# A change to a kernel

A Trainium2 kernel in raw Bass. Each change is traced through the code before it is run; then its result is given, and at the end why.

## The inputs

From the reference program:

~~~python
kernel_name = 'mk_gnn_preln_d1_gnn_r8_5a9f36'
_drawn_inputs = setup_inputs
def setup_inputs(seed: int=0):
    np.random.seed(seed)
    _w = jnp.asarray
    def _rec_inputs():
        import jax
        import jax.numpy as jnp
        _gk = jax.random.key(seed)
        x = -0.000202 + 1 * jax.random.normal(jax.random.fold_in(_gk, 1), (6250, 64), jnp.float32)
        src = jax.random.randint(jax.random.fold_in(_gk, 2), (200000,), 0, 6250, jnp.int32)
        dst = jax.random.randint(jax.random.fold_in(_gk, 3), (200000,), 0, 6250, jnp.int32)
        _o = jnp.argsort(dst, stable=True)
        src = src[_o]
        dst = dst[_o]
        return (x, src, dst)
    x, src, dst = _rec_inputs()
    def _L0_gnn_setup():
        import jax, jax.numpy as jnp
        import numpy as np
        N_NODES = 12500
        N_EDGES = 200000
        D = 64
        def _ngcf_conv(x, W1, W2, src, dst, n_nodes):
            ones = jnp.ones(src.shape[0], dtype=x.dtype)
            deg_out = jnp.clip(jax.ops.segment_sum(ones, src, num_segments=n_nodes), 1.0)
            deg_in = jnp.clip(jax.ops.segment_sum(ones, dst, num_segments=n_nodes), 1.0)
            norm = jax.lax.rsqrt(deg_out[src] * deg_in[dst])
            h_src = x[src]
            h_dst = x[dst]
            msg = (h_src @ W1 + h_src * h_dst @ W2) * norm[:, None]
            agg = jax.ops.segment_sum(msg, dst, num_segments=n_nodes)
            return x @ W1 + agg
        key = jax.random.key(seed)
        ks = jax.random.split(key, 8)
        s = 1.0 / np.sqrt(D)
        return {'x': jax.random.normal(ks[0], (N_NODES, D), dtype=jnp.float32), 'edge_src': jax.random.randint(ks[1], (N_EDGES,), 0, N_NODES, dtype=jnp.int32), 'edge_dst': jax.random.randint(ks[2], (N_EDGES,), 0, N_NODES, dtype=jnp.int32), 'W1_1': jax.random.normal(ks[3], (D, D), dtype=jnp.float32) * s, 'W2_1': jax.random.normal(ks[4], (D, D), dtype=jnp.float32) * s, 'W1_2': jax.random.normal(ks[5], (D, D), dtype=jnp.float32) * s, 'W2_2': jax.random.normal(ks[6], (D, D), dtype=jnp.float32) * s}
    _L0_gnn_all = _L0_gnn_setup()
    _L0_gnn_in = {k: v for k, v in _L0_gnn_all.items() if k in ('W1_1', 'W2_1', 'W1_2', 'W2_2')}
    del _L0_gnn_all
    return {'x': x, 'src': src, 'dst': dst, 'L0_gnn_W1_1': _L0_gnn_in['W1_1'], 'L0_gnn_W2_1': _L0_gnn_in['W2_1'], 'L0_gnn_W1_2': _L0_gnn_in['W1_2'], 'L0_gnn_W2_2': _L0_gnn_in['W2_2']}
def setup_inputs(seed=0):
    import zlib
    import numpy as np
    out = dict(_drawn_inputs(seed))
    spreads = {}
    factors = {}
    for name, (base, spread) in spreads.items():
        noise = np.random.default_rng([zlib.crc32(name.encode()), seed]).standard_normal(out[name].shape)
        drawn = base * np.exp(spread * noise) if base else spread * noise
        out[name] = jnp.asarray(drawn.astype(out[name].dtype))
    for name, factor in factors.items():
        out[name] = (out[name] * factor).astype(out[name].dtype)
    return out
~~~

## The kernel

This version passes the check below. Parts that the changes do not touch are left out, as marked.

~~~python
from contextlib import ExitStack
import numpy as np
import concourse.bass as bass
from concourse import mybir
ACT = mybir.ActivationFunctionType
ALU = mybir.AluOpType
AX = mybir.AxisListType
BF16 = mybir.dt.bfloat16
FP16 = mybir.dt.float16
FP8 = mybir.dt.float8e4
FP8E5 = mybir.dt.float8e5
F32 = mybir.dt.float32
I16 = mybir.dt.int16
I32 = mybir.dt.int32
U8 = mybir.dt.uint8
N, E, F = 6250, 200000, 64
T = 49
NP = T * 128
HC = 1584
D = 3
CH = T + 1
W = 2088
GW = 168
GD = GW * D
NG = 13
# ... lines 26 to 32 stand in the diff
CHUNKS = E // CHUNK
EP = 205056
FAR = 1 << 20
KM = 8192
A_ONE = 512.0
# ... lines 38 to 40 left out
UW = 24
BW = 8
UB = UW // BW
RES = NG - 1 - NB
# ... lines 45 to 50 left out
PARTS = ((3, 5), (5, 8), (8, 11), (11, 14), (14, 17), (0, 3))
NPART = len(PARTS)
def group_windows(g):
    return min(GW, W - g * GW)
def tiles_done(g):
    return T if g == NG - 1 else GD * (g + 1) // 128
def host_arrays(x, src, dst, w11, w21, w12, w22):
# ... lines 58 to 68 left out
    xt = np.zeros((F, NP), x.dtype)
# ... lines 70 to 76 left out
C_ID, C_Q = 0, 128
# ... lines 78 to 80 left out
def constants():
# ... lines 82 to 85 left out
    c[:, C_G:C_G + NG] = GD * np.arange(NG)
    return c
class Count:
    def __init__(self, sem):
        self.sem, self.n = sem, 0
    def up(self, instruction):
        instruction.then_inc(self.sem, 1)
        self.n += 1
        return self.n
SEQ = list(range(RES, NG - 1)) + list(range(RES)) + [NG - 1]
ORDER = [(1, g) for g in range(NG)] + [(2, g) for g in SEQ]
# ... lines 97 to 102 stand in the diff
SEGMENTS += [(tiles_done(g - 1), tiles_done(g)) for g in range(NG - 3, NG)]
NF1 = len(FIRST_PIECES)
NF2 = len(SEGMENTS)
def features_at(layer, t):
    pieces = FIRST_PIECES if layer == 1 else SEGMENTS
    return 1 + next(i for i, (a, b) in enumerate(pieces) if a <= t < b) + (NF1 if layer == 2 else 0)
def row_tiles(g):
    return (0 if g == 0 else tiles_done(g - 1)), tiles_done(g)
def out_n(g):
    return min(group_windows(g) * D, N - g * GD)
# ... lines 113 to 131 left out
def parts_for(g, k0, k1):
    last = g * GW + k1 * UW - 1
# ... lines 134 to 138 left out
def build(nc, sd, dl, lasts, srch, xr, xt, w, cst, out):
    ctx = ExitStack()
    def sb(name, shape, dt):
        return ctx.enter_context(nc.sbuf_tensor(name, shape, dt))
    def sem(name):
        return ctx.enter_context(nc.semaphore(name))
    def scratch(name, shape, dt):
        return nc.dram_tensor(name, shape, dt, kind="Internal").ap()
# ... lines 147 to 150 left out
    first_dram = scratch("first_dram", [WP, 1], I32)
# ... lines 152 to 156 left out
    H0_BANK = {len(H0_AT) + j: b for j, b in enumerate((6, 3, 4, 5, 2))}
    RING = 3
    C = sb("C", [128, C_END], F32)
    wt = sb("wt", [128, 2 * F], F32)
# ... lines 161 to 170 stand in the diff
    S = sb("S", [128, 4 * NP + 4 * CH * LAST], FP8)
    hT = S[:, 0:4 * NP].bitcast(F32)
    AL = S[:, 4 * NP:4 * NP + 4 * CH * LAST]
    OH_BYTES = 2 * UW * (128 + 2 * CH) + PIECE * R8 * 4 + 2 * 2 * UW * R8 * 2 + 12 * WP
    OH = sb("OH", [128, OH_BYTES], FP8)
    oh_at = [0]
    def take_oh(n, dt, size):
        v = OH[:, oh_at[0]:oh_at[0] + n * size].bitcast(dt)
        oh_at[0] += n * size
        assert oh_at[0] <= OH_BYTES
        return v
    oh_lo = take_oh(2 * UW * 64, I16, 2).rearrange("p (b x) -> p b x", b=2)
    oh_hi = take_oh(2 * UW * CH, BF16, 2).rearrange("p (b x) -> p b x", b=2)
# ... lines 184 to 193 stand in the diff
    rows = sb("rows", [128, T, F], F32)
    sm = sb("sm", [128, 1408], F32)
    i1 = sb("i1", [128, 2, WG], I32)
    row = sb("row", [1, 132], F32)
    xi = sb("xi", [128, 6], I32)
    sd8 = sb("sd8", [128, 2], I32)
    io = sb("io", [128, GD], FP16)
    ring = sb("ring", [128, RING, UB * CH], F32)
    xoh = sb("xoh", [128, 2, GD], FP16)
    xg = sb("xg", [128, 2, 2 * F], FP16)
# ... lines 204 to 231 left out
    def bank(b, n=1):
        return PS[:, 512 * b:512 * (b + n)]
# ... lines 234 to 253 left out
    part16 = lay(3 * PT3, I16, 2).rearrange("p (k x) -> p k x", k=3)
    part_q = lay(2 * PT3, BF16, 2).rearrange("p (k x) -> p k x", k=2)
    keys = AL[0:1, 0:4 * WP].bitcast(F32)
    idf = C[:, C_ID:C_ID + 128]
# ... lines 258 to 264 left out
    gs_16 = g_sd.bitcast(I16).rearrange("p (w n c) -> p w n c", n=XS, c=4)[:, :, 0:128, 0]
    s_last, s_cst, s_idf, s_w, s_x = (sem(f"s_{x}") for x in ("last", "cst", "idf", "w", "x"))
# ... lines 267 to 277 stand in the diff
    v_own, v_oh, v_tab, v_part, v_neg, v_diag = (sem(f"v_{x}") for x in ("own", "oh", "tab", "part", "neg", "diag"))
    v_idx = [sem(f"v_idx{i}") for i in range(2)]
    v_sub, v_var, v_rn, v_norm, v_idb = (sem(f"v_{x}") for x in ("sub", "var", "rn", "norm", "idb"))
    v_key, v_top, v_w8, v_e8, v_off, v_x8 = (sem(f"v_{x}") for x in ("key", "top", "w8", "e8", "off", "x8"))
    v_degi, v_dinv, v_dego, v_dro = (sem(f"v_{x}") for x in ("degi", "dinv", "dego", "dro"))
    v_rows, v_gq, v_xoh, v_t, v_m, v_u, v_o = (sem(f"v_{x}") for x in ("rows", "gq", "xoh", "t", "m", "u", "o"))
    v_gm, v_two, v_sc, v_chk, v_sort, v_bad, v_flag = (
        sem(f"v_{x}") for x in ("gm", "two", "sc", "chk", "sort", "bad", "flag"))
    a_in, a_part, a_chunk, a_below, a_v = (sem(f"a_{x}") for x in ("in", "part", "chunk", "below", "v"))
    a_sq, a_root, a_tr, a_h0, a_h, a_a, a_gq = (sem(f"a_{x}") for x in ("sq", "root", "tr", "h0", "h", "a", "gq"))
    a_y, a_e, a_g = (sem(f"a_{x}") for x in ("y", "e", "g"))
    p_tr, p_v, p_h0, p_a, p_h, p_l = (sem(f"p_{x}") for x in ("tr", "v", "h0", "a", "h", "l"))
    p_half, p_e, p_g, p_sc, p_flag = (sem(f"p_{x}") for x in ("half", "e", "g", "sc", "flag"))
    ended = sem("ended")
# ... lines 292 to 303 left out
    def sums(u):
        return (bank(UB * (u % 2), UB).rearrange("p (b x) -> p b x", b=UB)[:, :, 0:CH * (BW + 1)]
# ... lines 306 to 309 left out
    def acc(i):
        return bank(i % 3)
    def acc_nodes(i, p0, p1):
        return acc(i)[p0:p1, 0:D * group_windows(ORDER[i][1])].rearrange("p (j w) -> p w j", j=D)
    def by_window(x):
        return x.rearrange("p (w j) -> p w j", j=D)
# ... lines 316 to 336 stand in the diff
                        gqs[layer][:, t0:t1, :]).then_inc(signal, 16)
        def spill(g):
            e.wait_ge(a_a, LAST_OF[g] + 1)
            e.dma_start(a_dram[g], a_buf(g).bitcast(I32)).then_inc(s_aw[g % NB], 16)
        def reload(i, half):
            layer, g = ORDER[i + NB]
            e.wait_ge(p_half, 2 * i + half + 1)
# ... lines 344 to 346 left out
                else:
                    e.wait_ge(s_aw[g % NB], 64)
# ... lines 349 to 358 stand in the diff
        e.dma_start(C[:, 0:C_Q], cst[:, 0:C_Q]).then_inc(s_idf, 16)
        e.dma_start(wt[:, :], w).then_inc(s_w, 16)
# ... lines 361 to 373 left out
        e.dma_start(dinv_dram.rearrange("a (w q j) -> (a q) w j", w=WG, j=D),
                    r_i.rearrange("p (w j) -> p w j", j=D)).then_inc(s_dv, 16)
# ... lines 376 to 379 left out
                                  ap=[[1, 8], [0, 128 // 8], [1, 1]])).then_inc(s_key[4], 16)
        for g in MADE[6:9]:
# ... lines 382 to 389 stand in the diff
        e.dma_start(dst_i[:, 0:1564], bass.AP(tensor=dl.tensor, offset=0, ap=[[1563, 128], [1, 1564]])).then_inc(s_dst, 16)
        for i in range(NG):
# ... lines 392 to 418 stand in the diff
               allow_small_or_imprecise_dtypes=True).then_inc(g_cst, 1)
        e.iota(i8[:, 2 * R8:], [[1, R8]], base=0, channel_multiplier=0, allow_small_or_imprecise_dtypes=True).then_inc(g_cst, 1)
        e.iota(io[:, :].rearrange("p (j w) -> p j w", j=D), [[1, D], [D, GW]], base=0, channel_multiplier=0, allow_small_or_imprecise_dtypes=True).then_inc(g_cst, 1)
        def gather(k, p):
            table, to = ((dl, chunks), (sd, g_sd3))[k]
# ... lines 424 to 429 left out
            w0, w1 = PARTS[p]
# ... lines 431 to 450 left out
        e.wait_ge(s_gt[0], 16)
        e.indirect_dma_start(xg[:, 0, :], None, g_dram[0],
                             bass.IndirectOffsetOnAxis(ap=sd8[:, 0:1], axis=0)).then_inc(g_xg, 16)
        e.wait_ge(s_gt[2], 16)
        e.wait_ge(s_gt[1], 16)
        e.indirect_dma_start(xg[:, 1, :], None, g_dram[1],
                             bass.IndirectOffsetOnAxis(ap=sd8[:, 0:1], axis=0)).then_inc(g_xg, 16)
    def vector(e):
        own = Count(v_own)
        def then(instruction):
# ... lines 461 to 468 stand in the diff
            e.wait_ge(last, 1)
        def first_chunks():
# ... lines 471 to 476 left out
        def first_edges():
            w0, w1 = PARTS[0]
            w_ = slice(w0, w1)
            e.wait_ge(g_row[0][0], 16 * (w1 - w0))
# ... lines 481 to 494 left out
        def make_keys(p):
            w0, w1 = PARTS[p]
# ... lines 497 to 502 left out
            if p:
                e.wait_ge(a_part, 3 * p)
            own.up(e.tensor_scalar(part16[:, 0, 0:n * 128], s_, 4, 7, ALU.logical_shift_right, ALU.bitwise_and))
            own.up(e.tensor_scalar(part16[:, 1, 0:n * 128], s_, 7, None, ALU.logical_shift_right))
            e.tensor_scalar(part16[:, 2, 0:n * 128], s_, 1, 7, ALU.logical_shift_right, ALU.bitwise_and).then_inc(v_part, 1)
# ... lines 508 to 535 left out
        def low_factors(g, k0, k1):
            w0, n = g * GW + k0 * UW, (k1 - k0) * UW
            shape = [128, n, R8, 2]
# ... lines 539 to 544 left out
        def high_one_hots(u):
            g, k = UNITS[u]
            w0 = g * GW + k * UW
# ... lines 548 to 550 left out
            e.tensor_tensor(hi_unit(u)[:, :, 0:T, :],
                            il2.unsqueeze(1).to_broadcast([128, UW // 2, T, 2]),
                            hi_t[:, w0:w0 + UW].rearrange("p (w c) -> p w c", c=2).unsqueeze(2)
                            .to_broadcast([128, UW // 2, T, 2]), ALU.is_equal).then_inc(v_oh, 1)
        def low_one_hots(u, first):
            n0 = (UNITS[u][1] - first) * UW
            job = job_of(u)
            v0 = JOBS[job].index(u) * UW * R8
            e.wait_ge(a_v, job + 1)
            e.tensor_tensor(oh_lo[:, u % 2, :].rearrange("p (w a b c) -> p w a b c", a=R8, b=R8 // 2, c=2),
# ... lines 561 to 563 left out
                            .to_broadcast([128, UW, R8, R8 // 2, 2]), ALU.mult).then_inc(v_oh, 1)
# ... lines 565 to 579 left out
        def extra_windows():
# ... lines 581 to 584 left out
            e.tensor_scalar(w8, q8, 1.0 / D, 0.25, ALU.mult, ALU.add).then_inc(v_w8, 1)
        def extra_edges():
# ... lines 587 to 590 left out
            then(e.tensor_scalar(late, rel8, float(D), float(FAR), ALU.is_ge, ALU.mult))
            own.up(e.tensor_copy(lo8, lo8i))
            own.up(e.tensor_copy(hi8, hi8i))
            own.up(e.tensor_scalar(ok8, rel8, float(D), None, ALU.is_lt))
            then(e.tensor_tensor(dst8, sd8[:, 1:2], late, ALU.add))
# ... lines 596 to 607 stand in the diff
        first_chunks()
        e.tensor_scalar(negative_q, q3, -1.0, None, ALU.mult).then_inc(v_neg, 1)
        next_chunks(1)
        e.wait_ge(s_x, 16)
        norm_mean(0)
        first_edges()
        norm_mean(1)
        next_chunks(2)
# ... lines 616 to 631 stand in the diff
        for u in range(NU):
            g, k = UNITS[u]
            for p in range(1, NPART):
# ... lines 635 to 682 left out
        def scaled_rows(i):
            t0, t1 = FIRST_PIECES[i]
# ... lines 685 to 687 left out
        def low_half(layer, i):
            t0, t1 = (FIRST_PIECES if layer == 1 else SEGMENTS)[i]
            e.wait_ge(a_gq, i + 1 + (NF1 if layer == 2 else 0))
            e.scalar_tensor_tensor(gqs[layer][:, t0:t1, F:2 * F], rows[:, t0:t1, :], G1S if layer == 1 else s2,
                                   gqs[layer][:, t0:t1, 0:F], ALU.mult, ALU.subtract).then_inc(v_gq, 1)
        def extra_one_hot(i):
            g = ORDER[i][1]
# ... lines 695 to 701 stand in the diff
                            io[:, :].rearrange("p (j w) -> p j w", j=D)[:, :, 0:n // D], off8[:, g:g + 1], 1.0 / A_ONE,
                            ALU.is_equal, ALU.mult).then_inc(v_xoh, 1)
        def check_entries(g):
            n = 4 * group_windows(g)
# ... lines 706 to 713 left out
        def scale(i):
            layer, g = ORDER[i]
            n, b = group_windows(g) * D, i % 2
            h, T_, U_ = hT[:, g * GD:g * GD + n], Yt[:, b, 0:n], Ut[:, b, 0:n]
# ... lines 718 to 726 stand in the diff
            if i == 0:
                e.wait_ge(a_h0, 13)
            if i == NG:
                e.wait_ge(a_e, NG)
            e.tensor_tensor(U_[0:F], T_[0:F], h[0:F], ALU.add).then_inc(v_u, 1)
            e.tensor_tensor(U_[F:128], T_[0:F], h[0:F], ALU.mult).then_inc(v_u, 1)
# ... lines 733 to 740 left out
        def second_scale():
            unit_ = float(1 << 23)
            e.wait_ge(p_sc, 1)
            then(e.tensor_reduce(rf[:, 0:1], bank(6)[0:1, 0:128], AX.X, ALU.max))
# ... lines 745 to 749 left out
            e.tensor_copy(s2, bank(6)[:, 128:129]).then_inc(v_sc, 1)
            e.tensor_copy(inv, bank(6)[:, 129:130]).then_inc(v_sc, 1)
# ... lines 752 to 760 stand in the diff
            e.wait_ge(v_sort, 1)
            own.up(e.tensor_reduce(worst, checks, AX.X, ALU.max))
# ... lines 763 to 820 left out
    def scalar(e):
        def square(k):
            t0, t1 = HALVES[k]
            e.wait_ge(v_sub, k + 1)
            e.activation(xsq[:, t0:t1, :], xc[:, t0:t1, :], ACT.Square).then_inc(a_sq, 1)
        def square_root(v, n):
            e.activation(tmp[:, 0:n], v, ACT.Sqrt).then_inc(a_root, 1)
        def chunk_signs(p):
            w0, w1 = PARTS[p]
# ... lines 830 to 833 left out
            for j in range(w0, w1):
                made = e.activation(signs[:, j - w0, 0:CHUNKS], l_i, ACT.Sign, bias=near_q[:, j:j + 1], accum_out=below[0][:, j:j + 1])
            made.then_inc(a_chunk, 1)
        def edge_signs(p):
            w0, w1 = PARTS[p]
# ... lines 839 to 844 left out
            e.wait_ge(g_row[0][p], 16 * (w1 - w0))
            for j in range(w0, w1):
                made = e.activation(signs[:, j - w0, :], chunks[:, slot(p, j), :], ACT.Sign, bias=near_q[:, j:j + 1], accum_out=below[1][:, j:j + 1])
            made.then_inc(a_below, 1)
        def key_inputs(p):
            w0, w1 = PARTS[p]
# ... lines 851 to 858 left out
            e.activation(s16[:, 0:n * 128].rearrange("p (w n) -> p w n", n=128), gs_16[:, s0:s0 + n, :], ACT.Copy)
            for j in range(n):
                made = e.activation(rel[:, j * XS:(j + 1) * XS], gs[:, s0 + j, :, 1], ACT.Relu, bias=negative_q[:, w0 + j:w0 + j + 1])
            made.then_inc(a_in, 1)
        def key_parts(p):
            w0, w1 = PARTS[p]
            n = (w1 - w0) * 128
            e.wait_ge(v_part, p + 1)
# ... lines 867 to 874 stand in the diff
            from_ = bank(6).bitcast(BF16)
            e.wait_ge(p_tr, p + 1)
            e.activation(hi_t[:, w0 * 128:w1 * 128], from_[:, 512:512 + n], ACT.Copy).then_inc(a_tr, 1)
# ... lines 878 to 888 stand in the diff
            e.wait_ge(p_h0, job + 1)
            e.activation(hT[0:F, t0 * 128:(t0 + n) * 128], bank(H0_BANK.get(job, 6))[0:F, 0:n * 128], ACT.Copy).then_inc(a_h0, 1)
        def evict(u):
# ... lines 892 to 895 left out
            e.activation(ring[:, u % RING, :].rearrange("p (b s) -> p b s", b=UB), sums(u)[:, :, BW, :], ACT.Copy,
                         scale=BYTE).then_inc(a_h, 1)
            if k == 0 and stores_before(g):
                e.wait_ge(s_aw[g % NB], 16 * stores_before(g))
            e.activation(a_words(g)[:, :, k * UW:(k + 1) * UW].rearrange("p s (b w) -> p b s w", b=UB),
                         sums(u)[:, :, 0:BW, :].rearrange("p b x s -> p b s x"), ACT.Copy, scale=BYTE).then_inc(a_a, 1)
# ... lines 902 to 935 left out
        def high_half(layer, i):
# ... lines 937 to 942 left out
            e.activation(gqs[layer][:, t0:t1, 0:F], rows[:, t0:t1, :], ACT.Copy,
                         scale=G1S if layer == 1 else s2).then_inc(a_gq, 1)
        def second_part(i):
# ... lines 946 to 950 left out
            e.activation(by_window(Yt[0:F, b, 0:n]), acc_nodes(i, F, 128), ACT.Copy,
                         scale=A_ONE / G1S if layer == 1 else inv[F:128]).then_inc(a_y, 1)
        def relu(g):
            n = group_windows(g) * D
            e.wait_ge(p_e, g + 1)
            e.activation(hT[0:F, g * GD:g * GD + n], proj(g)[0:F, 0:n], ACT.Relu).then_inc(a_e, 1)
# ... lines 957 to 1000 left out
    def tensor(e):
        def table_transposes(p):
            n = PARTS[p][1] - PARTS[p][0]
            to = bank(6).bitcast(BF16)
            if p:
                e.wait_ge(a_tr, 2 * p)
                e.wait_ge(a_v, jobs_by(KEYS_AT[p]))
            else:
                e.wait_ge(v_idb, 1)
            e.wait_ge(a_part, 3 * p + 1)
            for k in range(2):
                for j in range(n):
                    made = e.transpose(to[:, 512 * k + 128 * j:512 * k + 128 * (j + 1)], part_q[:, k, 128 * j:128 * (j + 1)], idb[:, :])
            made.then_inc(p_tr, 1)
        def spread_weights(job):
            u = JOBS[job][0] - 2
            parts = parts_for(*(UNITS[JOBS[job][-1]][0], UNITS[JOBS[job][-1]][1], UNITS[JOBS[job][-1]][1] + 1))
# ... lines 1018 to 1024 stand in the diff
            if u > H0_AT[0]:
                e.wait_ge(a_h0, len([x for x in H0_AT if x <= u]))
            pieces = runs(job)
# ... lines 1028 to 1042 stand in the diff
            if job == 0:
                e.wait_ge(v_norm, 2)
                e.wait_ge(a_tr, 2 * NPART)
            elif H0_BANK.get(job, 6) == 6:
                e.wait_ge(a_h0, job)
            if job in H0_BANK:
                e.wait_ge(a_v, NJ)
                e.wait_ge(a_a, NU if H0_BANK[job] < 3 else NU - 1)
            else:
                e.wait_ge(a_v, jobs_by(H0_AT[job]))
            for j in range(min(4, T - t0)):
                made = e.transpose(bank(H0_BANK.get(job, 6))[0:F, j * 128:(j + 1) * 128], rows[:, t0 + j, :], idf)
            made.then_inc(p_h0, 1)
        def extra_sources():
            e.wait_ge(v_x8, 2)
            e.matmul(bank(7)[:, 0:T], lhsT=x_lo, rhs=x_hi, start=False, stop=False,
                     skip_group_check=True).then_inc(p_h, 1)
        def count_sources(u):
            e.wait_ge(a_h, u + 1)
            e.matmul(bank(7)[:, 0:UB * CH], lhsT=idf, rhs=ring[:, u % RING, :], start=u == 0, stop=u == NU - 1,
                     skip_group_check=True).then_inc(p_h, 1)
        def windows(u):
# ... lines 1065 to 1068 left out
            for j in range(UW):
                x = j % BW
                to = sums(u)[:, j // BW, x::BW - x, :]
                made = e.matmul(to, lhsT=oh_lo[:, u % 2, j * 64:(j + 1) * 64].bitcast(FP8E5),
                                rhs=hi[:, j // 2, :, j % 2].unsqueeze(1).to_broadcast([128, 2, CH]),
                                start=x == 0, stop=x == BW - 1, skip_group_check=True)
            made.then_inc(p_a, 1)
# ... lines 1076 to 1078 left out
        for u in range(NU):
# ... lines 1080 to 1084 left out
            if u in H0_AT:
                h0_transposes(H0_AT.index(u))
            if u == 1:
                e.wait_ge(s_idf, 16)
            windows(u)
            if u:
                count_sources(u - 1)
        extra_sources()
# ... lines 1093 to 1098 stand in the diff
            if a == 0:
                if i == 0:
                    e.wait_ge(a_a, NU)
                if i >= 3:
                    e.wait_ge(v_t, i - 2)
            for s in range(a, b):
                for half in range(2):
                    if s == ROWS[half][0]:
                        if layer == 1 and NB <= g < NG - 1:
                            e.wait_ge(s_ar[g % NB][half], 16 * (g // NB))
                        if layer == 2 and g < RES:
                            e.wait_ge(s_ar[g % NB][half], 16 * (RES // NB + g // NB + 1))
                piece = features_at(layer, s)
                if i in (0, NG) and (s == 0 or features_at(layer, s - 1) != piece):
                    e.wait_ge(v_gq, piece)
                made = e.matmul(acc(i)[:, 0:n], lhsT=gqs[layer][:, s, :], rhs=a_bytes(g, s), start=s == 0, stop=False)
                if s in (HALVES[0][1] - 1, T - 1):
                    made.then_inc(p_half, 1)
# ... lines 1117 to 1135 left out
        def transpose_rows(g):
# ... lines 1137 to 1140 left out
            for t in range(t0, t1):
                made = e.transpose(bank(5)[:, (t - t0) * F:(t - t0 + 1) * F], hT[0:F, t * 128:(t + 1) * 128],
                                   C[0:F, C_ID:C_ID + F])
            made.then_inc(p_g, 1)
        def largest():
            e.wait_ge(v_gm, 1)
            e.transpose(bank(6)[0:1, 0:128], gm, idf).then_inc(p_sc, 1)
# ... lines 1148 to 1155 stand in the diff
        aggregate_extra(1)
        aggregate(2, 8, 26)
        project(0)
        aggregate(2, 26, 38)
        project(1)
        aggregate(2, 38, T)
        aggregate_extra(2)
        aggregate(3, 0, 4)
        transpose_rows(0)
        aggregate(3, 4, 14)
# ... lines 1166 to 1208 left out
        for i in range(NG + 3, 2 * NG - 1):
            aggregate(i, 0, 24)
            if i == NG + 6:
                e.wait_ge(v_bad, 1)
                e.matmul(bank(7)[0:1, 0:2], lhsT=bad[:, 2:3], rhs=bad[:, 0:4:3], start=True, stop=True).then_inc(p_flag, 1)
# ... lines 1214 to 1220 left out
    s_slow, s_back, z_v, z_sub, z_sq, z_var, z_root, z_deg = (
        sem(x) for x in ("s_slow", "s_back", "z_v", "z_sub", "z_sq", "z_var", "z_root", "z_deg"))
    z_near, z_uv, z_done, z_src = sem("z_near"), sem("z_uv"), sem("z_done"), sem("z_src")
    s_feat, s_edge, s_xout = sem("s_feat"), sem("s_edge"), sem("s_xout")
    t_vg, t_vp, t_pv, t_vv = (sem(x) for x in ("t_vg", "t_vp", "t_pv", "t_vv"))
    g_msg = [sem(f"g_msg{i}") for i in range(2)]
# ... lines 1227 to 1245 left out
    NF = PT * FB
# ... lines 1247 to 1251 left out
    def slow_sync(e):
# ... lines 1253 to 1255 left out
        for layer in (1, 2):
# ... lines 1257 to 1259 left out
        e.dma_start(xout, xt).then_inc(s_xout, 16)
# ... lines 1261 to 1264 left out
        for layer in (1, 2):
# ... lines 1266 to 1270 left out
    def slow_scalar(e):
        for k, (t0, t1) in enumerate(HALVES):
            e.wait_ge(z_sub, k + 1)
            e.activation(xsq_s[:, t0:t1, :], xc[:, t0:t1, :], ACT.Square).then_inc(z_sq, 1)
# ... lines 1275 to 1280 left out
    def slow_tensor(e):
        def sums_of(start, stop):
            for b in range(T // PT):
                made = e.matmul(bank(b)[:, 0:NF], lhsT=soh, rhs=near[:, b * NF:(b + 1) * NF], start=start, stop=stop)
            return made
        e.wait_ge(z_src, 1)
        e.matmul(bank(0)[:, 0:T], lhsT=soh, rhs=shi, start=True, stop=False).then_inc(t_pv, 1)
        with e.Fori(0, HC) as c:
            take(e, t_vp, 2)
            e.matmul(bank(0)[:, 0:T], lhsT=soh, rhs=shi, start=False, stop=False).then_inc(t_pv, 1)
        take(e, t_vp)
        e.matmul(bank(0)[:, 0:T], lhsT=soh, rhs=shi, start=False, stop=True).then_inc(t_pv, 1)
        for layer in (1, 2):
# ... lines 1294 to 1302 left out
            with e.Fori(0, T) as t:
                take(e, t_vp)
                e.transpose(bank(7)[:, 0:128], uvc, idf).then_inc(t_pv, 1)
# ... lines 1306 to 1309 left out
    def slow_vector(e):
        def then(instruction):
            instruction.then_inc(t_vv, 1)
            take(e, t_vv)
# ... lines 1314 to 1342 left out
        with e.Fori(0, HC) as c:
            e.tensor_scalar(soh, il[:, :], dlo[:, bass.ds(c, 1)], None, ALU.is_equal).then_inc(t_vp, 1)
            e.tensor_scalar(shi, il[:, 0:T], dhi[:, bass.ds(c, 1)], None, ALU.is_equal).then_inc(t_vp, 1)
# ... lines 1346 to 1348 left out
        e.tensor_scalar(deg_o, bank(0)[:, 0:T], 1.0, None, ALU.max).then_inc(z_deg, 1)
# ... lines 1350 to 1355 left out
        for layer in (1, 2):
# ... lines 1357 to 1363 left out
            with e.Fori(0, HC) as c:
                e.tensor_copy(cidx, sidx[:, bass.ds(c, 1)]).then_inc(t_vg, 1)
                e.tensor_scalar(soh, il[:, :], dlo[:, bass.ds(c, 1)], None, ALU.is_equal).then_inc(t_vp, 1)
                e.tensor_scalar(shi, il[:, 0:T], dhi[:, bass.ds(c, 1)], None, ALU.is_equal).then_inc(t_vv, 1)
                take(e, t_vv)
                e.wait_ge(g_msg[layer - 1], c * 16 + 16)
                e.tensor_tensor(near3, msg.unsqueeze(1).to_broadcast([128, T, FB]),
                                shi.unsqueeze(2).to_broadcast([128, T, FB]), ALU.mult).then_inc(t_vp, 1)
# ... lines 1372 to 1374 left out
            for b in range(T // PT):
                e.tensor_copy(agg[:, b * NF:(b + 1) * NF], bank(b)[:, 0:NF]).then_inc(t_vv, 1)
# ... lines 1377 to 1387 left out
            with e.Fori(0, T) as t:
                e.tensor_copy(uvc, uv[:, bass.ds(t, 1), :].rearrange("p a f -> p (a f)")).then_inc(t_vp, 1)
                take(e, t_pv)
                e.tensor_copy(uvt, bank(7)[:, 0:128]).then_inc(t_vp, 1)
                take(e, t_pv)
                if layer == 1:
                    to = rows[:, bass.ds(t, 1), :].rearrange("p a f -> p (a f)")
                    e.tensor_scalar(to, layer_out(1), 0.0, None, ALU.max).then_inc(t_vp, 1)
                else:
                    to = xout[:, bass.ds(t * 128, 128)]
# ... lines 1398 to 1409 stand in the diff
    with ctx, nc.Block() as block:
        @block.vector
        def _(e):
            both_ways(e, vector, slow_vector)
        @block.scalar
        def _(e):
            both_ways(e, scalar, slow_scalar)
        @block.tensor
        def _(e):
            both_ways(e, tensor, slow_tensor)
        @block.gpsimd
        def _(e):
# ... lines 1422 to 1428 stand in the diff
    nc = _bacc.Bacc("TRN2", target_bir_lowering=False, num_devices=1)
    arrays = host_arrays(x, src, dst, L0_gnn_W1_1, L0_gnn_W2_1, L0_gnn_W1_2, L0_gnn_W2_2)
    arrays = {f"in_{k}_dram": v for k, v in arrays.items()}
    args = [nc.dram_tensor(k, v.shape, mybir.dt.from_np(v.dtype), kind="ExternalInput").ap() for k, v in arrays.items()]
# ... lines 1433 to 1436 left out
~~~

## The check

Each version is built for the chip and then run in the instruction-level simulator with its race detector on. The run must end, and the outputs must be finite and agree with the reference within bounds. A version can fail by a data race, a semaphore race, a deadlock, NaN or inf, wrong values, a read of memory that it has not written, or a refusal by the build. The simulator fills memory that was never written with NaN and refuses most reads of bytes that still belong to an earlier tile.

## Change 1, to the kernel above

~~~diff
--- before.py
+++ after.py
@@ -26,7 +26,7 @@
 WG = 17
 WP = WG * 128
 R8 = 8
-BIG = 32768.0
+BIG = 131072.0
 BYTE = 256.0
 SLOTS, XS = 128, 144
 CHUNK = 500
@@ -97,6 +97,7 @@
 AT = {x: i for i, x in enumerate(ORDER)}
 KNOWN = tiles_done(NG - 4)
 ROWS = ((0, 25), (25, CH))
+ND, NX = 4, 6
 HALVES = ((0, 25), (25, T))
 FIRST_PIECES = [(0, 2), (2, 8), (8, 16), (16, 28), (28, T)]
 SEGMENTS = [(t, min(t + 8, KNOWN)) for t in range(0, KNOWN, 8)]
@@ -161,10 +162,11 @@
     il = sb("il", [128, 128], BF16)
     i8 = sb("i8", [128, 3 * R8], BF16)
     ih = sb("ih", [128, 2 * T], BF16)
-    idb, idn = (sb(x, [128, 128], BF16) for x in ("idb", "idn"))
-    diag_k = sb("diag_k", [128, 128 * R8], BF16)
-    ones_r = sb("ones_r", [1, 128], BF16)
-    square_r = sb("square_r", [1, R8], BF16)
+    idb = sb("idb", [128, 128], BF16)
+    diag_1, diag_2 = (sb(x, [128, 128 * R8], BF16) for x in ("diag_1", "diag_2"))
+    powers = sb("powers", [128, 2 * R8], I16)
+    ip = sb("ip", [128, 1], F32)
+    minus_big = sb("minus_big", [128, 1], F32)
     AW = 4 * CH * GW
     AB = sb("AB", [128, NB * AW], FP8)
     LAST = group_windows(NG - 1)
@@ -184,10 +186,12 @@
     u_lo = take_oh(PIECE * R8 * 2, BF16, 2)
     v_lo = take_oh(2 * 2 * UW * R8, BF16, 2).rearrange("p (j x) -> p j x", j=2)
     a_t = take_oh(2 * WP, BF16, 2)
-    hi_t, b_q, b2_q, val_q = (take_oh(WP, BF16, 2) for _ in range(4))
+    hi_t, p1_q, p2_q, val_q = (take_oh(WP, BF16, 2) for _ in range(4))
     oh_at[0] = 0
     gqs = {i: take_oh(T * 2 * F, FP16, 2).rearrange("p (t f) -> p t f", f=2 * F) for i in (1, 2)}
-    dinv, Yt, Ut, xo = (take_oh(2 * GD, F32, 4).rearrange("p (b d) -> p b d", b=2) for _ in range(4))
+    dinv = take_oh(ND * GD, F32, 4).rearrange("p (b d) -> p b d", b=ND)
+    Yt, Ut = (take_oh(2 * GD, F32, 4).rearrange("p (b d) -> p b d", b=2) for _ in range(2))
+    xo = OH[:, 0:NX * 4 * GD].bitcast(F32).rearrange("p (b d) -> p b d", b=NX)
     g2_bytes = OH[:, T * 4 * F:2 * T * 4 * F]
     dst_i = g2_bytes[:, 0:4 * HC].bitcast(I32)
     not_sorted = g2_bytes[:, 4 * HC:6 * HC].bitcast(BF16)
@@ -267,11 +271,11 @@
     s_dst, s_dv = sem("s_dst"), sem("s_dv")
     s_key = [sem(f"s_key{i}") for i in range(5)]
     s_gt = [sem(f"s_gt{i}") for i in range(3)]
-    s_dinv = [sem(f"s_dinv{i}") for i in range(2)]
-    s_xt = [sem(f"s_xt{i}") for i in range(2)]
+    s_dinv = [sem(f"s_dinv{i}") for i in range(ND)]
+    s_xt = [sem(f"s_xt{i}") for i in range(NX)]
     s_aw = [sem(f"s_aw{i}") for i in range(NB)]
     s_ar = [[sem(f"s_ar{i}{h}") for h in range(2)] for i in range(NB)]
-    s_out = [sem(f"s_out{i}") for i in range(2)]
+    s_out = [sem(f"s_out{i}") for i in range(NX)]
     g_cst, g_xg = sem("g_cst"), sem("g_xg")
     g_row = [[sem(f"g_row{i}{j}") for j in range(NPART)] for i in range(2)]
     g_x8 = [sem(f"g_x8{i}") for i in range(2)]
@@ -316,21 +320,24 @@
     def proj(i):
         return bank(3 + i % 2)
     def sync(e):
-        def load_group(i):
+        def load_roots(i):
             layer, g = ORDER[i]
-            n, b = group_windows(g) * D, i % 2
+            n, b = group_windows(g) * D, i % ND
             if i == 0:
                 e.wait_ge(s_dv, 16)
                 e.wait_ge(v_oh, 2 * NU)
-            if i >= 2:
-                e.wait_ge(v_m, i - 1)
+            if i >= ND:
+                e.wait_ge(v_m, i - ND + 1)
             e.dma_start(dinv[0:F, b, 0:n], dinv_dram[:, g * GD:g * GD + n].to_broadcast([F, n])).then_inc(s_dinv[b], 16)
-            if layer == 2:
-                k = i - NG
-                if k >= 2:
-                    e.wait_ge(s_out[k % 2], 16 * (k // 2))
-                mo = out_n(g)
-                e.dma_start(xo[0:F, b, 0:mo], xt[:, g * GD:g * GD + mo]).then_inc(s_xt[b], 16)
+        def load_input(k):
+            g, b = SEQ[k], k % NX
+            if k == 0:
+                e.wait_ge(s_gt[0], 16)
+                e.wait_ge(p_half, 2 * NG)
+            if k >= NX:
+                e.wait_ge(s_out[b], 16 * (k // NX))
+            mo = out_n(g)
+            e.dma_start(xo[0:F, b, 0:mo], xt[:, g * GD:g * GD + mo]).then_inc(s_xt[b], 16)
         def keep_features(layer, t0, t1, signal):
             e.wait_ge(v_gq, features_at(layer, t1 - 1))
             e.dma_start(g_dram[layer - 1].rearrange("(t p) f -> p t f", p=128)[:, t0:t1, :],
@@ -349,10 +356,9 @@
             c_ = slice(GW * ROWS[half][0], GW * ROWS[half][1])
             e.dma_start(a_buf(g).bitcast(I32)[:, c_], a_dram[g][:, c_]).then_inc(s_ar[g % NB][half], 16)
         def store(g):
-            i = AT[2, g]
-            b, k, mo = i % 2, i - NG, out_n(g)
+            k, mo = SEQ.index(g), out_n(g)
             e.wait_ge(v_o, k + 1)
-            e.dma_start(out[:, g * GD:g * GD + mo], xo[0:F, b, 0:mo]).then_inc(s_out[k % 2], 16)
+            e.dma_start(out[:, g * GD:g * GD + mo], xo[0:F, k % NX, 0:mo]).then_inc(s_out[k % NX], 16)
         e.dma_start(l_i, lasts.to_broadcast([128, CHUNKS])).then_inc(s_last, 16)
         e.dma_start(C[:, C_Q:C_END], cst[:, C_Q:C_END]).then_inc(s_cst, 16)
         e.dma_start(rows_flat, xr).then_inc(s_x, 16)
@@ -382,8 +388,8 @@
             spill(g)
         spill(0)
         spill(1)
-        load_group(0)
-        load_group(1)
+        for i in range(ND):
+            load_roots(i)
         spill(2)
         keep_features(1, 0, T, s_gt[0])
         e.wait_ge(p_a, NU)
@@ -392,27 +398,36 @@
             if i + NB < NG - 1:
                 reload(i, 0)
                 reload(i, 1)
-            if i + 2 < NG:
-                load_group(i + 2)
+            if i < NG - 2:
+                load_roots(i + ND)
         keep_features(2, 0, tiles_done(NG - 2), s_gt[2])
+        load_roots(NG - 2 + ND)
         keep_features(2, tiles_done(NG - 2), T, s_gt[1])
-        load_group(NG)
-        load_group(NG + 1)
+        for k in range(NX - 1):
+            load_input(k)
+        load_roots(NG - 1 + ND)
         for i in range(NG):
             if i + NB < NG - 1:
                 reload(NG + i, 0)
             if i:
                 store(SEQ[i - 1])
-                if i + 1 < NG:
-                    load_group(NG + i + 1)
+                if i + ND - 1 < NG:
+                    load_roots(NG + i + ND - 1)
+            if i + NX - 1 < NG:
+                load_input(i + NX - 1)
             if i + NB < NG - 1:
                 reload(NG + i, 1)
         store(SEQ[-1])
-        e.wait_ge(s_out[0], 16 * 7)
-        e.wait_ge(s_out[1], 16 * 6)
+    def stored(e):
+        for b in range(NX):
+            e.wait_ge(s_out[b], 16 * len(range(b, NG, NX)))
     def gpsimd(e):
         e.iota(il[:, :], [[1, 128]], base=0, channel_multiplier=0,
                allow_small_or_imprecise_dtypes=True).then_inc(g_cst, 1)
+        e.iota(ip[:, :], [[0, 1]], base=0, channel_multiplier=1, allow_small_or_imprecise_dtypes=True).then_inc(g_cst, 1)
+        for k in range(2):
+            e.iota(powers[:, k * R8:(k + 1) * R8], [[-128 * (k + 1), R8]], base=128 * (127 + 18 - k) - (k << 15),
+                   channel_multiplier=0).then_inc(g_cst, 1)
         e.iota(ih[:, :].rearrange("p (s c) -> p s c", c=2), [[1, T], [0, 2]], base=0, channel_multiplier=0,
                allow_small_or_imprecise_dtypes=True).then_inc(g_cst, 1)
         e.iota(i8[:, 0:2 * R8].rearrange("p (s c) -> p s c", c=2), [[1, R8], [0, 2]], base=0, channel_multiplier=0,
@@ -461,8 +476,9 @@
             e.wait_ge(v_own, own.up(instruction))
         def rsqrt(r, v, n, roots, last):
             s, u = tmp[:, 0:n], tmp[:, 64:64 + n]
+            then(e.reciprocal(r, v))
             e.wait_ge(a_root, roots)
-            then(e.reciprocal(r, s))
+            then(e.tensor_tensor(r, r, s, ALU.mult))
             then(e.tensor_tensor(u, r, r, ALU.mult))
             then(e.scalar_tensor_tensor(u, u, -0.5, v, ALU.mult, ALU.mult))
             e.scalar_tensor_tensor(r, u, 1.5, r, ALU.add, ALU.mult).then_inc(last, 1)
@@ -596,12 +612,21 @@
             e.tensor_tensor(off8, dst8.to_broadcast([128, NG]), C[:, C_G:C_G + NG], ALU.subtract).then_inc(v_off, 1)
             e.tensor_scalar(x_lo, il[:, :], lo8, None, ALU.is_equal).then_inc(v_x8, 1)
             e.tensor_scalar(x_hi, il[:, 0:T], hi8, ok8, ALU.is_equal, ALU.mult).then_inc(v_x8, 1)
-        e.wait_ge(g_cst, 4)
+        def spread_tables():
+            e.tensor_scalar(idb[:, :], il[:, :], ip[:, :], None, ALU.is_equal).then_inc(v_idb, 1)
+            e.memset(minus_big[:, :], -BIG).then_inc(v_diag, 1)
+            for k, to in enumerate((diag_1, diag_2)):
+                e.scalar_tensor_tensor(to[:, :].rearrange("p (w k) -> p w k", k=R8),
+                                       il[:, :].unsqueeze(2).to_broadcast([128, 128, R8]), ip[:, :],
+                                       powers[:, k * R8:(k + 1) * R8].bitcast(BF16).unsqueeze(1).to_broadcast([128, 128, R8]),
+                                       ALU.is_equal, ALU.mult).then_inc(v_diag, 1)
+        e.wait_ge(g_cst, 7)
         e.memset(oh_hi[:, 0, :].rearrange("p (w s c) -> p w s c", s=CH, c=2)[:, :, T, :], 1.0).then_inc(v_own, 1)
         own.n += 1
         e.memset(oh_hi[:, 1, :].rearrange("p (w s c) -> p w s c", s=CH, c=2)[:, :, T, :], 1.0).then_inc(v_own, 1)
         own.n += 1
         ones = own.n
+        spread_tables()
         e.wait_ge(s_last, 16)
         e.wait_ge(s_cst, 16)
         e.tensor_scalar(near_q, q3, -1.0, 0.5, ALU.mult, ALU.add).then_inc(v_neg, 1)
@@ -616,16 +641,7 @@
         next_chunks(3)
         norm_subtract(0)
         next_chunks(4)
-        e.wait_ge(s_idf, 16)
-        e.tensor_copy(idb[:, :], idf).then_inc(v_idb, 1)
-        e.tensor_scalar(idn[:, :], idf, -BIG, None, ALU.mult).then_inc(v_diag, 1)
         next_edges(1)
-        e.memset(ones_r[:, :], 1.0).then_inc(v_diag, 1)
-        e.scalar_tensor_tensor(square_r[:, :], i8[0:1, 2 * R8:], -BIG, i8[0:1, 2 * R8:], ALU.mult, ALU.mult).then_inc(v_diag, 1)
-        e.wait_ge(v_diag, 1)
-        e.scalar_tensor_tensor(diag_k[:, :].rearrange("p (w k) -> p w k", k=R8),
-                               idn[:, :].unsqueeze(2).to_broadcast([128, 128, R8]), -2.0,
-                               i8[:, 2 * R8:].unsqueeze(1).to_broadcast([128, 128, R8]), ALU.mult, ALU.mult).then_inc(v_diag, 1)
         make_keys(0)
         norm_subtract(1)
         factors = first = 0
@@ -695,7 +711,7 @@
             n = group_windows(g) * D
             if i == 0:
                 e.wait_ge(v_off, 1)
-                e.wait_ge(g_cst, 5)
+                e.wait_ge(g_cst, 8)
             if i >= 2:
                 e.wait_ge(p_l, i - 1)
             e.tensor_scalar(xoh[:, i % 2, 0:n].rearrange("p (j w) -> p j w", j=D),
@@ -718,9 +734,9 @@
             e.wait_ge(a_y, i + 1)
             e.scalar_tensor_tensor(by_window(T_[0:F]), acc_nodes(i, 0, F), A_ONE / G1S if layer == 1 else inv[0:F],
                                    by_window(T_[0:F]), ALU.mult, ALU.add).then_inc(v_t, 1)
-            e.wait_ge(s_dinv[b], 16 * (i // 2 + 1))
+            e.wait_ge(s_dinv[i % ND], 16 * (i // ND + 1))
             e.wait_ge(v_t, i + 1)
-            e.tensor_tensor(T_[0:F], T_[0:F], dinv[0:F, b, 0:n], ALU.mult).then_inc(v_m, 1)
+            e.tensor_tensor(T_[0:F], T_[0:F], dinv[0:F, i % ND, 0:n], ALU.mult).then_inc(v_m, 1)
             e.wait_ge(v_m, i + 1)
             if i >= 2:
                 e.wait_ge(p_e, i - 1)
@@ -752,9 +768,10 @@
             e.wait_ge(v_sc, 2)
         def add_input(g):
             i = AT[2, g]
-            b, k, mo = i % 2, i - NG, out_n(g)
+            k, mo = i - NG, out_n(g)
+            b = k % NX
             e.wait_ge(p_e, i + 1)
-            e.wait_ge(s_xt[b], 16 * (k // 2 + 1))
+            e.wait_ge(s_xt[b], 16 * (k // NX + 1))
             e.tensor_tensor(xo[0:F, b, 0:mo], proj(i)[0:F, 0:mo], xo[0:F, b, 0:mo], ALU.add).then_inc(v_o, 1)
         def flag_parts():
             e.wait_ge(v_chk, NG)
@@ -867,8 +884,9 @@
             if p:
                 e.wait_ge(p_tr, p)
             e.activation(part_q[:, :, 0:n], part16[:, 0:2, 0:n], ACT.Copy).then_inc(a_part, 1)
-            e.activation(b_q[:, w0 * 128:w1 * 128], part16[:, 2, 0:n], ACT.Copy).then_inc(a_part, 1)
-            e.activation(b2_q[:, w0 * 128:w1 * 128], part16[:, 2, 0:n], ACT.Square).then_inc(a_part, 1)
+            for k, to in enumerate((p1_q, p2_q)):
+                e.activation(to[:, w0 * 128:w1 * 128].bitcast(I16), part16[:, 2, 0:n], ACT.Copy,
+                             scale=128.0 * (k + 1), bias=128.0 * 127).then_inc(a_part, 1)
         def table_copies(p):
             w0, w1 = PARTS[p]
             n = (w1 - w0) * 128
@@ -878,11 +896,13 @@
             e.activation(a_t[:, 2 * w0 * 128:2 * w1 * 128].rearrange("p (w c) -> p w c", c=2),
                          from_[:, 0:n].unsqueeze(2).to_broadcast([128, n, 2]), ACT.Copy).then_inc(a_tr, 1)
         def spread(job):
+            if job == 0:
+                e.wait_ge(v_diag, 1)
             n = len(JOBS[job]) * UW * R8
             e.wait_ge(p_v, job + 1)
             if job >= 2:
                 e.wait_ge(v_oh, 2 * (JOBS[job - 2][-1] + 1))
-            e.activation(v_lo[:, job % 2, 0:n], bank(6)[:, 0:n], ACT.Relu).then_inc(a_v, 1)
+            e.activation(v_lo[:, job % 2, 0:n], bank(6)[:, 0:n], ACT.Relu, bias=minus_big[:, :]).then_inc(a_v, 1)
         def h0_copy(job):
             t0 = 4 * job
             n = min(4, T - t0)
@@ -1018,7 +1038,7 @@
             e.wait_ge(v_tab, parts)
             e.wait_ge(a_part, 3 * parts)
             if job == 0:
-                e.wait_ge(v_diag, 4)
+                e.wait_ge(v_diag, 3)
             else:
                 e.wait_ge(a_v, job)
             e.wait_ge(a_tr, 2 * max([1] + [p + 1 for p in range(1, NPART) if KEYS_AT[p] <= u]))
@@ -1028,15 +1048,11 @@
             for i, (tile, q0, n, at_) in enumerate(pieces):
                 to = bank(6)[:, at_ * R8:(at_ + n) * R8].rearrange("p (w k) -> p w k", k=R8)
                 t_ = slice(128 * tile, 128 * (tile + 1))
-                shape = [128, n, R8]
-                e.matmul(to, lhsT=val_q[:, t_], rhs=idb[:, q0:q0 + n].unsqueeze(2).to_broadcast(shape),
+                e.matmul(to, lhsT=val_q[:, t_], rhs=idb[:, q0:q0 + n].unsqueeze(2).to_broadcast([128, n, R8]),
                          start=i == 0, stop=False, skip_group_check=True)
-                e.matmul(to, lhsT=b2_q[:, t_], rhs=idn[:, q0:q0 + n].unsqueeze(2).to_broadcast(shape),
-                         start=False, stop=False, skip_group_check=True)
-                e.matmul(to, lhsT=b_q[:, t_], rhs=diag_k[:, q0 * R8:(q0 + n) * R8].rearrange("p (w k) -> p w k", k=R8),
-                         start=False, stop=False, skip_group_check=True)
-                made = e.matmul(to, lhsT=ones_r[:, :], rhs=square_r[:, :].unsqueeze(1).to_broadcast([1, n, R8]),
-                                start=False, stop=i == len(pieces) - 1, skip_group_check=True)
+                for table, diag in ((p1_q, diag_1), (p2_q, diag_2)):
+                    made = e.matmul(to, lhsT=table[:, t_], rhs=diag[:, q0 * R8:(q0 + n) * R8].rearrange("p (w k) -> p w k", k=R8),
+                                    start=False, stop=i == len(pieces) - 1 and table is p2_q, skip_group_check=True)
             made.then_inc(p_v, 1)
         def h0_transposes(job):
             t0 = 4 * job
@@ -1093,6 +1109,9 @@
         count_sources(NU - 1)
         for job in H0_BANK:
             h0_transposes(job)
+        def keep_on(n):
+            for _ in range(n):
+                e.matmul(bank(1), lhsT=idb[:, :], rhs=idb[:, :].unsqueeze(1).to_broadcast([128, 4, 128]), start=True, stop=True)
         def aggregate(i, a, b):
             layer, g = ORDER[i]
             n = group_windows(g) * D
@@ -1148,8 +1167,12 @@
         def scale_columns():
             e.wait_ge(v_two, 3)
             e.matmul(bank(6)[:, 128:130], lhsT=rf[:, 4:132], rhs=rf[:, 2:4], start=True, stop=True).then_inc(p_sc, 1)
-        aggregate(0, 0, T)
-        aggregate(1, 0, T)
+        keep_on(10)
+        for a, b in FIRST_PIECES[0:3]:
+            aggregate(0, a, b)
+            aggregate(1, a, b)
+        aggregate(0, FIRST_PIECES[3][0], T)
+        aggregate(1, FIRST_PIECES[3][0], T)
         e.wait_ge(a_h0, 13)
         aggregate(2, 0, 8)
         aggregate_extra(0)
@@ -1398,12 +1421,14 @@
                     e.tensor_tensor(to, layer_out(2), to, ALU.add).then_inc(t_vp, 1)
             e.drain().then_inc(z_done, 1)
             e.wait_ge(z_done, layer)
-    def both_ways(e, fast, slow):
+    def both_ways(e, fast, slow, last=None):
         fast(e)
         e.wait_ge(v_flag, 1)
         e.drain().then_inc(ended, 1)
         reg = e.alloc_register("flag")
         e.reg_load(reg, flag_i[0:1, 0:1])
+        if last:
+            last(e)
         with e.If_ne(reg, 0):
             e.wait_ge(ended, 5)
             slow(e)
@@ -1422,7 +1447,7 @@
             both_ways(e, gpsimd, slow_gpsimd)
         @block.sync
         def _(e):
-            both_ways(e, sync, slow_sync)
+            both_ways(e, sync, slow_sync, stored)
 def kernel(x, src, dst, L0_gnn_W1_1, L0_gnn_W2_1, L0_gnn_W1_2, L0_gnn_W2_2):
     import concourse.bacc as _bacc
     from concourse.bass_utils import run_bass_kernel_spmd as _run
~~~

### Trace

1. Hunks in order.
 - `BIG` goes from 32768 to 131072. `ND, NX = 4, 6` is added.
 - Tiles: `idn`, `diag_k`, `ones_r`, `square_r` leave; `diag_1`, `diag_2`, `powers`, `ip`, `minus_big` arrive.
 - OH layout: `b_q`, `b2_q` become `p1_q`, `p2_q`; `dinv` has 4 slots; `xo` moves to the first bytes of `OH` with 6 slots.
 - Semaphores: `s_dinv` 4, `s_xt` 6, `s_out` 6.
 - Sync: `load_group` splits into `load_roots` and `load_input`; `store` and the loops change; the final waits move to `stored`.
 - GpSimd: three more iotas on `g_cst`.
 - Vector: `rsqrt` reordered, `spread_tables` added, `g_cst` waits 7 and 8, slot indices in `scale` and `add_input`.
 - Scalar: `p1_q`/`p2_q` made as bit patterns; `spread` gets a bias and a `v_diag` wait.
 - Tensor: three matmuls per piece; `keep_on`; pieces of aggregates 0 and 1 interleaved.
 - `both_ways` gets `last`.

2. Do the bit patterns give the right one-hot? `p1_q` bits are 128·(127+b), which as bf16 is 2^b; `p2_q` is 2^(2b). `powers` for k=0 starts at 128·145, step -128: 2^(18-j). For k=1 it starts at 18432-32768 = -14336 = 0xC800, sign set, exponent 144: -2^17, step -256 gives -2^(17-2j). All values fit int16. With y = 2^(b-j) the sum is 2^17(2y-y²), and the bias leaves val - BIG(1-y)². At y=1 that is val; the nearest miss, y=1/2, is -32768, the old gap. For a match the largest partial sum is near 2^18, below the old near-49·32768, so rounding does not worsen. Relu removes the rest.

3. Are the new operands legal? `ACT.Copy` takes immediate scale and bias, which the Trainium skill's ScalarE page gives as `func(scale * in + bias)`; the results, at most 18048, are exact. Relu takes its bias as a [128,1] tile. `idb` compares bf16 `il` with the fp32 pointer `ip`. The int16 iota lacks `allow_small_or_imprecise_dtypes`; whether the builder asks for it there is not printed and carries no verdict.

4. Counts. `g_cst`: il, ip, two powers, ih, two i8 make 7, io makes 8; both waits agree. `v_diag`: `minus_big` 1, `diag_1` 2, `diag_2` 3; tensor waits 3 and scalar waits 1. `a_part` stays at three per part, so `3 * parts` still holds.

5. The removed `e.wait_ge(s_idf, 16)` used to order `idf` for tensor through `v_idb`. Who orders it now? `if u == 1: e.wait_ge(s_idf, 16)` remains. `h0_transposes(0)` stands before it in a trip, but waits `a_tr` 2·6, which needs all six table parts; an `H0_AT[0]` of 0 or 1 would need all of them that early. The list is not printed; later transposes are behind the wait.

6. `keep_on` writes bank 1. Can scalar still be reading `sums(u)` in banks 0-2? Just before, `h0_transposes` runs over `H0_BANK` in the order 6, 3, 4, 5, 2; its last job has bank 2, so it waits `a_a` for NU. Every eviction is finished. `idb` was waited for in `table_transposes(0)`. The output is 512 fp32, one bank. Aggregate 1 overwrites it with `start=s == 0` on the same engine; the PSUM page says its writes land in issue order. Closed.

7. Interleaving: pieces (0,2), (2,8), (8,16) run for 0 then 1, then 16..49 each. Of these two, the `v_gq` wait exists only for i=0, and its piece always precedes the same piece of i=1. Banks 0 and 1 differ. `p_half` rises at s=24 and 48 in the order 0, 0, 1, 1, so `2 * i + half + 1` is intact.

8. OH space: gqs 2·12544, dinv 4·504·4 = 8064, Yt and Ut 4032 each: 41216, as before. First dinv load waits `v_oh` 2·NU; one-hots wait `a_v`, which waits the matmuls over the tables, so the larger dinv overwrites nothing live. Roots: slot i%4, wait `v_m` i-3, the multiply of i-4. Loads: 0..3; 4..14; 15; 16; then 17..25. Scale 13 waits `s_dinv[1]` for 64, loads 1, 5, 9, 13. Agrees.

9. `xo` covers 12096 bytes of `gqs[1]` (12544). Who still reads those? The DMA to `g_dram[0]`, closed by `s_gt[0]` 16, and the layer-1 matmuls, by `p_half` 26. That count means aggregate 12 ended only if no layer-2 aggregate passes s=24 first; the calls around there are left out. `reload` counts `p_half` in index order as well. Later slots: k=6 waits `s_out[0]` 16, issued one line earlier; k=12 waits 32. `add_input` waits 16·(k//6+1). Final: slot 0 three stores, others two.

10. Deadlock? Sync reaches `load_input(0)` after all layer-1 reloads and both `keep_features`, so aggregate 12 needs nothing behind it. `load_roots(16)` waits scale 12. In the second loop `store(SEQ[0])` needs `v_o` 1, with roots to 16 already loaded. No cycle. `stored` follows the `ended` increment; only the untaken slow branch could overlap it.

11. `rsqrt` now starts with `then(e.reciprocal(r, v))` before `e.wait_ge(a_root, roots)`. Formerly the root's completion also ordered vector's own write of `v`; the VectorE page warns that a same-engine read after write needs a semaphore. Whether the callers already wait for `v` stands in lines left out. The arithmetic v⁻¹·√v is sound for positive v.

12. SBUF grows by 2048+32+4+4 minus 256+256+16, about 1.5 KiB. NB and PIECE are not printed, so the total cannot be formed; semaphores grow by 10.

13. Weighing: no printed line shows a fault. The riskiest new access with visible lines is `xo` over `gqs[1]`, closed by `s_gt[0]` and `p_half` 26. The residual doubt is the early read of `v` in `rsqrt`, which would be a data race, then tight space. The forecast is a pass.

Verdict before the run: it passes the check (chance of passing: 66 in 100).

### Result

The version passed the check. It also gave the right result on a Trainium2 chip.

## Why change 1 passed

A near version deadlocked:

~~~text
DeadlockException: Deadlock detected!
simulate(): machine quiescent with 40 timeline(s) still parked — deadlock:
  core 0 I-1239: parked on SemWait { wait: SyncWait { sync_type: semaphore, id: 116, ant_name: Some("s_dinv1"), wait_mode: sem_ge_imm, wait_value: Some(80), wait_reg: None }, receive_overhead_ns: 11 }
  core 0 I-2529: parked on SemWait { wait: SyncWait { sync_type: semaphore, id: 213, ant_name: Some("p_l"), wait_mode: sem_ge_imm, wait_value: Some(19), wait_reg: None }, receive_overhead_ns: 4 }
[cut]
~~~

From that version to this one:

~~~diff
--- before.py
+++ after.py
@@ -412,6 +412,6 @@
             if i:
                 store(SEQ[i - 1])
-                if i + ND < NG:
-                    load_roots(NG + i + ND)
+                if i + ND - 1 < NG:
+                    load_roots(NG + i + ND - 1)
             if i + NX - 1 < NG:
                 load_input(i + NX - 1)
~~~

The place most easily broken is the hand-over of root loads from the first sync loop to the second. Scale `i` waits `s_dinv[i % ND]` for `16 * (i // ND + 1)`, so every index must be loaded once, in order. The passing version issues 0..3, then 4..14, then 15 and 16, and the second loop's `load_roots(NG + i + ND - 1)` for `i` = 1..9 gives 17..25.

The near version had `load_roots(NG + i + ND)` under `i + ND < NG`: `i` = 1..8 gives 18..25, and 17 is never loaded. Slot 1 then holds only loads 1, 5, 9 and 13, a count of 64. Scale 17 waits for 16·(17 // 4 + 1) = 80, the wait the message names on `s_dinv1`. The next slot-1 load, 21, first waits `v_m` for 21 - 4 + 1 = 18, which only scale 17's multiply supplies. Neither can move. The parked `p_l` wait is likely downstream; the message does not say which engine holds it.

The rule comes from the code: the semaphore count stands for the load index, so a skipped index starves its wait. The passing version also gave the right result on the chip; no chip run of the near version is shown.

The trace in hindsight. Step 8 decided it: it listed the loads as "15; 16; then 17..25", exactly the sequence the near version breaks, and step 10 found no cycle. Step 9's "issued one line earlier" is not exact: `load_roots(NG + i + ND - 1)` stands between `store(SEQ[i - 1])` and `load_input(i + NX - 1)` in that iteration. Recounted: `g_cst` 7 and 8, `v_diag` 3, the OH total 41216 bytes, 12096 bytes of `xo`, and slot 0's three stores all hold. Steps 5, 9 and 11 rest partly on left-out lines (`H0_AT`, the middle aggregate calls, the callers of `rsqrt`), and step 12 on the unprinted NB and PIECE. The result settles that the int16 iotas build, that the space suffices, and that the simulator's race detector reports nothing on the early read of `v`.

To carry over. When a prefetch depth changes and loads are split over a prologue and two loops, write out every index issued across the joins, and check each consumer's wait count against the loads of its slot.
